# A change to a kernel

A Trainium2 kernel in raw Bass. Each change is traced through the code before it is run; then its result is given, and at the end why.

## The inputs

From the reference program:

~~~python
kernel_name = 'mk_adaln_d1_jaxref_r8_f9d887'
~~~

The reference program's inputs, by name, type and shape:

~~~text
L0_attn_x: float32 [4, 1024, 256]
L0_attn_Wq: float32 [256, 256]
L0_attn_Wk: float32 [256, 64]
L0_attn_Wv: float32 [256, 64]
L0_attn_Wout: float32 [256, 256]
L0_ffn_gate_w: float32 [64, 256]
L0_ffn_gate_bias: float32 [64]
L0_ffn_w1: float32 [64, 64, 256]
L0_ffn_w2: float32 [64, 256, 64]
L0_ffn_shared_up: float32 [256, 256]
L0_ffn_shared_down: float32 [256, 256]
L0_c: float32 [4, 256]
L0_wmod: float32 [256, 1536]
~~~

## The kernel

This version passes the check below. Parts that the changes do not touch are left out, as marked.

~~~python
from contextlib import ExitStack
import numpy as np
import concourse.bass as bass
from concourse import mybir
F32 = mybir.dt.float32
BF16 = mybir.dt.bfloat16
F32R = mybir.dt.float32r
ALU = mybir.AluOpType
ACT = mybir.ActivationFunctionType
AX = mybir.AxisListType
P = 128
B, T, C = 4, 1024, 256
NT = T // P
CK = C // P
NH, NKV, HD = 16, 4, 16
G = NH // NKV
NQK = NH + NKV
QKV = (NH + 2 * NKV) * HD
HALF = HD // 2
PARTS = 6
KS = PARTS * HD
E, NG, TOPG, TOPK = 64, 8, 4, 6
EG = E // NG
EI = 64
SH = 256
RSF = 2.5
TH = 512
NTH = T // TH
TPH = TH // P
NSH = SH // P
NCH = E * EI // P
NQ = NSH + NCH
RING = 4
UNROLL = RING
FREE = 2
MODS = (0, 1, 3, 4)
TURNS = NCH // UNROLL
assert TURNS == NT
STEPS = NTH * NKV * NT
MASKED, SENTINEL, CHOSEN = -3.0e38, -3.2e38, 3.0e38
LN_EPS, RMS_EPS, SUM_EPS = 1e-5, 1e-6, 1e-20
def hold(eng, held, sem, value):
    eng.wait_ge(sem, value)
    eng.sem_inc(held, 1)
class Chain:
    def __init__(self, eng, sem, held, base=0, row=None, per=0):
        self.eng, self.sem, self.held, self.base, self.row, self.per = eng, sem, held, base, row, per
        self.n = 0
    def add(self, ins):
        ins.then_inc(self.sem, 1)
        self.n += 1
    def settle(self, apart=False):
        k = self.base + self.n
        if self.row is not None:
            k = self.row * self.per + k
        if apart:
            hold(self.eng, self.held, self.sem, k)
        else:
            self.eng.wait_ge(self.sem, k)
    def step(self, ins, apart=False):
        self.add(ins)
        self.settle(apart)
NP = NT // 2
ENC_ROW = NTH * NKV - 1 + TPH
NORM_GROUPS = ((0, TPH), (TPH, TPH + 2), (TPH + 2, NT))
NORM_STEPS = (47, 51)
DVE_ROW = 112
POOL_ROW = 3
DVE_TILE = 13
POOL_TILE = 5
PASSES = ((0, 0), (0, 1), (1, 0))
def tile_of(per, n, k=0):
    return n * per + (per + k)
def half_of(q, g):
    return q * NTH + (g + 1 + NTH)
def half_before(q, g):
    return q * NTH + (g + 1)
def adaln_layer(nc, x, cT, wmod, wq, wk, wv, wout, gate_w, gate_bias, w1, w2, up, down, cos, sin,
                eye, before, out):
    wT = nc.dram_tensor("gate_weights_T", [E, T], F32, kind="Internal").ap()
    with ExitStack() as ctx:
        def sb(name, shape, dt=F32):
            return ctx.enter_context(nc.sbuf_tensor(name, shape, dt))
        def sb_under(name, shape, dt=F32):
            with nc.sbuf_tensor(name, shape, dt) as t:
                return t
        def sem(name):
            return ctx.enter_context(nc.semaphore(name))
        psum = ctx.enter_context(nc.psum_tensor("psum", [P, 8, 512], F32))
        ident = sb("ident", [P, P])
        ident_b = sb("ident_b", [P, P], BF16)
        cos_sb, sin_sb = sb("cos_sb", [P, NT, HALF]), sb("sin_sb", [P, NT, HALF])
        before_sb = sb("before_sb", [P, NG, NG])
        bias_sb = sb("bias_sb", [P, E])
        wqkv_parts = sb("wqkv_parts", [P, 2, CK, QKV], F32R)
        wout_sb = sb("wout_sb", [P, NKV, C])
        gate_parts = sb("gate_parts", [P, 2, CK, E], F32R)
        minus_half = sb("minus_half", [P, NT])
        c_sb = sb("c_sb", [P, CK, B])
        silu = sb("silu", [P, CK, B])
        modcol = sb("modcol", [P, len(MODS) * CK, B])
        modrow = sb("modrow", [P, 2, B, C])
        xs = sb("xs", [P, B * NT, C])
# ... lines 104 to 109 left out
        h1_parts = sb("h1_parts", [P, 2, CK, P], F32R)
        ssq = sb("ssq", [P, 2])
        rrms = sb("rrms", [P, 2])
        qk = sb("qk", [P, NQK * HD])
# ... lines 114 to 117 left out
        QT = sb("QT", [KS, NH, T], BF16)
        KT = sb("KT", [KS, NKV, T], BF16)
# ... lines 120 to 136 left out
        VW = E + 2
# ... lines 138 to 145 left out
        wmod_sb = flat[:, 0:CK * 6 * C].rearrange("p (k n) -> p k n", k=CK)
        siluB = flat[:, CK * 6 * C:CK * 6 * C + CK * B * P].rearrange("p (k b n) -> p k b n", k=CK, b=B)
        rowtmp = enc_flat[:, 0:2 * B * C]
        wqkv_full = enc_flat[:, 2 * B * C:2 * B * C + CK * QKV].rearrange("p (k n) -> p k n", k=CK)
        gate_full = enc_flat[:, 2 * B * C + CK * QKV:2 * B * C + CK * (QKV + E)].rearrange("p (k n) -> p k n", k=CK)
# ... lines 151 to 157 left out
        squares = o_den
        exp_T = tmp_all[:, :, :].rearrange("p a t -> p (a t)")[0:E, 0:T].rearrange("p (h t) -> p h t", h=2)
        wT_sb = tmp_all[:, :, :].rearrange("p a t -> p (a t)")[0:E, 0:T]
        x_loaded = sem("x_loaded")
        w_loaded = sem("w_loaded")
        wmod_loaded = sem("wmod_loaded")
        zeros_set = sem("zeros_set")
        dve_chain = sem("dve_chain")
        tile_chain = sem("tile_chain")
        stat_chain = sem("stat_chain")
        pool_chain = sem("pool_chain")
        pool_tile_chain = sem("pool_tile_chain")
        pool_stat_chain = sem("pool_stat_chain")
        held = sem("held")
        held_pool = sem("held_pool")
        held_sp = sem("held_sp")
        held_pe = sem("held_pe")
        consts_set = sem("consts_set")
        silu_exp = sem("silu_exp")
        silu_ready = sem("silu_ready")
        mod_cols = sem("mod_cols")
        mod_rows = sem("mod_rows")
        mod_done = sem("mod_done")
        mods_set = sem("mods_set")
        p_stats = sem("p_stats")
        p_rstd = sem("p_rstd")
# ... lines 184 to 190 left out
        p_rrms = sem("p_rrms")
        p_parts = sem("p_parts")
        p_qrep = sem("p_qrep")
        p_krep = sem("p_krep")
        p_stackT = sem("p_stackT")
        p_copied = sem("p_copied")
# ... lines 197 to 232 left out
        block = ctx.enter_context(nc.Block())
        def rows(eng, row):
            with eng.Fori(0, B - 1) as b:
                row(b, True)
            row(B - 1, False)
        def loads_before(b, i, slot):
            return b * TURNS + i if slot < 2 else b * (TURNS + 1) + i + 1
        @block.sync
        def _(sp):
            sp.dma_start(c_sb[:, :, :], cT.rearrange("(k p) b -> p k b", p=P)).then_inc(wmod_loaded, 16)
            sp.dma_start(wmod_sb, wmod.rearrange("(k p) n -> p k n", p=P)).then_inc(wmod_loaded, 16)
            sp.dma_start(xs[:, 0:NT, :], x[0:T, :].rearrange("(t p) c -> p t c", p=P)).then_inc(x_loaded, 16)
            sp.dma_start(ident[:, :], eye).then_inc(w_loaded, 16)
            sp.dma_start(wqkv_full[:, :, 0:C], wq.rearrange("(k p) n -> p k n", p=P)).then_inc(w_loaded, 16)
            sp.dma_start(wqkv_full[:, :, C:C + 64], wk.rearrange("(k p) n -> p k n", p=P)).then_inc(w_loaded, 16)
            sp.dma_start(wqkv_full[:, :, C + 64:QKV], wv.rearrange("(k p) n -> p k n", p=P)).then_inc(w_loaded, 16)
            sp.dma_start(gate_full, gate_w.rearrange("(k p) e -> p k e", p=P)).then_inc(w_loaded, 16)
            sp.dma_start(cos_sb[:, :, :], cos.rearrange("(t p) f -> p t f", p=P)).then_inc(w_loaded, 16)
            sp.dma_start(sin_sb[:, :, :], sin.rearrange("(t p) f -> p t f", p=P)).then_inc(w_loaded, 16)
            sp.dma_start(before_sb[:, :, :], before.unsqueeze(0).broadcast_to([P, NG, NG])).then_inc(w_loaded, 16)
            sp.dma_start(bias_sb[:, :], gate_bias.unsqueeze(0).broadcast_to([P, E])).then_inc(w_loaded, 16)
            sp.wait_ge(zeros_set, 1)
            wo = wout.rearrange("(k g h) c -> g h k c", k=NKV, g=G)
            for g in range(G):
                sp.dma_start(wout_sb[32 * g:32 * g + HD, :, :], wo[g]).then_inc(w_loaded, 16)
            sp.dma_start(xs[:, NT:B * NT, :], x[T:B * T, :].rearrange("(t p) c -> p t c", p=P)).then_inc(x_loaded, 16)
            def row(b, more):
                hold(sp, held_sp, w2_lo, b * NQ + FREE)
                for q in range(NSH):
                    sp.dma_start(w1_ring[:, q + 2, :, :],
                                 up[:, q * P:(q + 1) * P].rearrange("(k p) n -> p k n", p=P)
                                 ).then_inc(chunk_loaded[q + 2], 16)
                    sp.dma_start(w2_ring[:, q + 2, :], down[q * P:(q + 1) * P, :]).then_inc(chunk_loaded[q + 2], 16)
                hold(sp, held_sp, wT_copied, b + 1)
                sp.dma_start(wT, wT_sb).then_inc(wT_stored, 16)
                hold(sp, held_sp, wT_stored, b * 16 + 16)
                with sp.Fori(0, TURNS) as i:
                    for j in range(UNROLL):
                        hold(sp, held_sp, w2_lo, b * NQ + i * UNROLL + (NSH + j - RING + 1 + FREE))
                        hold(sp, held_sp, weighted, b * (2 * NCH) + i * (2 * UNROLL) + (2 * j + 2))
                        for k in range(2):
                            src = wT[bass.ds(i * 2 * UNROLL + (2 * j + k), 1), :].broadcast_to([EI, T])
                            sp.dma_start(gw_ring[EI * k:EI * k + EI, j, :], src).then_inc(gw_loaded[j], 16)
                        sp.dma_start(w1_ring[:, j, :, :],
                                     w1[:, bass.ds(i * UNROLL * P + j * P, P)].rearrange("(k p) n -> p k n", p=P)
                                     ).then_inc(chunk_loaded[j], 16)
                        sp.dma_start(w2_ring[:, j, :], w2[bass.ds(i * UNROLL * P + j * P, P), :]
                                     ).then_inc(chunk_loaded[j], 16)
                for h in range(2):
                    hold(sp, held_sp, row_done, b * 2 + (h + 1))
                    n = NT // 2
                    sp.dma_start(out[bass.ds(b * T + h * (T // 2), T // 2), :].rearrange("(t p) c -> p t c", p=P),
                                 xs[:, bass.ds(b * NT + h * n, n), :]).then_inc(stored, 16)
            rows(sp, row)
            hold(sp, held_sp, stored, B * 32)
        @block.tensor
        def _(pe):
            def psum_b(k):
                return psum[:, k, :].bitcast(BF16)
            pe.wait_ge(wmod_loaded, 32)
            pe.wait_ge(silu_ready, 1)
            for m, mod in enumerate(MODS):
                for k in range(CK):
                    o = psum[:, 0, (m * CK + k) * B:(m * CK + k + 1) * B]
                    for c in range(CK):
                        mm = pe.matmul(o, wmod_sb[:, c, mod * C + k * P:mod * C + (k + 1) * P], silu[:, c, :],
                                       start=(c == 0), stop=(c == CK - 1))
            mm.then_inc(mod_cols, 1)
            for r, mod in enumerate((2, 5)):
                for b in range(B):
                    o = psum[:, 1 + r * 2 + b // 2, (b % 2) * C:(b % 2 + 1) * C]
                    for c in range(CK):
                        mm = pe.matmul(o, siluB[:, c, b, :], wmod_sb[:, c, mod * C:(mod + 1) * C],
                                       start=(c == 0), stop=(c == CK - 1))
            mm.then_inc(mod_rows, 1)
            pe.wait_ge(w_loaded, 16 * 13)
            pe.wait_ge(consts_set, 1)
            pe.wait_ge(mod_done, 1)
            pe.sem_inc(chunk_used, FREE)
            pe.sem_inc(h_psum, NTH)
            pe.sem_inc(p_xnT, 1)
            pe.sem_inc(p_qkv, 1)
            pe.sem_inc(p_stackT, 3)
            def transpose_x(n):
                pe.wait_ge(p_xn, tile_of(1, n, 1))
                pe.wait_ge(p_mod, tile_of(1, n))
                for k in range(CK):
                    mm = pe.transpose(psum[:, 2, k * P:(k + 1) * P], xn1[:, k * P:(k + 1) * P], ident[:, :])
                mm.then_inc(p_xnT, 1)
            def project(n):
                pe.wait_ge(p_h, tile_of(1, n, 1))
                pe.wait_ge(p_copied, tile_of(3, n))
                for k in range(CK):
                    for a, c in PASSES:
                        mm = pe.matmul(psum[:, 3, 0:QKV], h1_parts[:, a, k, :], wqkv_parts[:, c, k, :],
                                       start=(k == 0 and (a, c) == PASSES[0]),
                                       stop=(k == CK - 1 and (a, c) == PASSES[-1]))
                mm.then_inc(p_qkv, 1)
            def transpose_stack(bank, heads):
                for i, h in enumerate(heads):
                    mm = pe.transpose(psum_b(bank)[0:KS, i * P:(i + 1) * P],
                                      stack[:, h, :, :].rearrange("p a d -> p (a d)"), ident_b[:, :])
                mm.then_inc(p_stackT, 1)
            def transpose_low(n):
                pe.wait_ge(p_parts, tile_of(1, n, 1))
                pe.wait_ge(p_qrep, tile_of(1, n, 1))
                transpose_stack(3, range(0, 8))
            def transpose_high(n, more):
                pe.wait_ge(p_copied, tile_of(3, n, 1))
                transpose_stack(3, range(8, NH))
                pe.wait_ge(p_krep, tile_of(1, n, 1))
                if more:
                    pe.wait_ge(p_mod, tile_of(1, n + 1, 1))
                transpose_stack(2, range(NH, NQK))
            transpose_x(0)
            with pe.Fori(0, NT - 1) as i:
                project(i)
                transpose_x(i + 1)
                transpose_low(i)
                transpose_high(i, True)
            project(NT - 1)
            transpose_low(NT - 1)
            transpose_high(NT - 1, False)
            def row(b, more):
                def logits(st, pair):
                    th, kv, s = st // (NKV * NT), st // NT % NKV, st % NT
                    n = 2 * st + pair
                    if n == 2:
                        pe.wait_ge(bank_read, b * (NT // 2) + 2)
                    if n >= 3:
                        pe.wait_ge(exp_done, b * 2 * STEPS + (n - 2))
                    for k in range(2):
                        mm = pe.matmul(psum[:, 2 * (n % 3) + k, :], KT[:, kv, s * P:(s + 1) * P],
                                       QT[:, kv * G + 2 * pair + k, th * TH:(th + 1) * TH], start=True, stop=True)
                    mm.then_inc(logits_ready, 1)
                def attend(st):
                    kv, s = st // NT % NKV, st % NT
# ... lines 370 to 374 left out
                    for g in range(G):
                        mm = pe.matmul(psum[32 * g:32 * g + 32, 6, :], V1[:, s, kv, :], probs[:, st % 3, g, :],
                                       start=(s == 0), stop=(s == NT - 1))
                    mm.then_inc(pv_done, 1)
                def project_out(i, kvs):
                    bank, col = (7, (i % 2) * C) if i < TPH else (i - TPH, 0)
# ... lines 381 to 506 left out
        def _(act):
            act.wait_ge(wmod_loaded, 32)
            act.activation(silu[:, :, :], c_sb[:, :, :], ACT.Exp, scale=-1.0).then_inc(silu_exp, 1)
            act.sem_inc(p_mod, 1)
            act.sem_inc(p_squares, 2)
# ... lines 512 to 515 left out
            act.sem_inc(hid_hi, NTH)
            def modulate_tile(n):
                act.wait_ge(p_xnT, tile_of(1, n, 1))
                act.wait_ge(p_qkv, tile_of(1, n))
                for k in range(CK):
                    for o in (h1_full[:, k, :], h1_parts[:, 0, k, :]):
                        a = act.activation(o, psum[:, 2, k * P:(k + 1) * P], ACT.Identity,
                                           bias=curmod1[:, k:k + 1], scale=curmod1[:, k + CK:k + CK + 1])
                a.then_inc(p_mod, 1)
            def square(n, i):
                act.wait_ge(p_qkv, tile_of(1, n, 1))
                act.activation(V1[:, bass.ds(i, 1), :, 0:HD].squeeze(1),
                               psum[:, 3, NQK * HD:QKV].rearrange("p (k d) -> p k d", k=NKV),
                               ACT.Copy).then_inc(p_v, 1)
                act.wait_ge(p_squares, tile_of(2, n))
                act.activation(squares[:, 0:NH * HD], psum[:, 3, 0:NH * HD], ACT.Square,
                               accum_out=ssq[:, 0:1]).then_inc(p_squares, 1)
                act.activation(squares[:, NH * HD:NQK * HD], psum[:, 3, NH * HD:NQK * HD], ACT.Square,
                               accum_out=ssq[:, 1:2]).then_inc(p_squares, 1)
            def replicate(n):
                act.wait_ge(p_parts, tile_of(1, n, 1))
                for src, dst in ((0, 1), (0, 3), (5, 2)):
                    a = act.activation(stack[:, 0:NH, dst, :], stack[:, 0:NH, src, :], ACT.Copy)
                a.then_inc(p_qrep, 1)
            def copy_stack(n, k, dst, bank):
                act.wait_ge(p_stackT, tile_of(3, n, k))
                h = dst.shape[1]
                act.activation(dst, psum[:, bank, :].bitcast(BF16)[0:KS, 0:h * P].rearrange("p (h t) -> p h t", h=h),
                               ACT.Copy).then_inc(p_copied, 1)
            def copy_low(n, i):
                copy_stack(n, 1, QT[:, 0:8, bass.ds(i * P, P)], 3)
            def copy_high(n, i):
                copy_stack(n, 2, QT[:, 8:16, bass.ds(i * P, P)], 3)
                copy_stack(n, 3, KT[:, :, bass.ds(i * P, P)], 2)
            modulate_tile(0)
            with act.Fori(0, NT - 1) as i:
                square(i, i)
                modulate_tile(i + 1)
                replicate(i)
                copy_low(i, i)
                copy_high(i, i)
            square(NT - 1, NT - 1)
            replicate(NT - 1)
            copy_low(NT - 1, NT - 1)
            copy_high(NT - 1, NT - 1)
            def row(b, more):
                def modulate_pair(p, bank):
                    act.wait_ge(xnT_ready, b * NP + (p + 1))
                    if p:
                        act.wait_ge(hT_ready, b * NP + min(p, 2))
                    for k in range(CK):
                        a = act.activation(h_full[p][:, k, :], psum[:, bank, 2 * k * P:2 * (k + 1) * P], ACT.Identity,
                                           bias=curmod2[:, k:k + 1], scale=curmod2[:, k + CK:k + CK + 1])
                    a.then_inc(h_modulated, 1)
                def expose(h):
                    act.wait_ge(logit_psum, b * 2 + (h + 1))
                    act.activation(exp_T[:, h, :], psum[0:E, 6 + h, :], ACT.Exp,
                                   scale=-1.0).then_inc(escore, 1)
# ... lines 574 to 649 left out
        def _(pool):
            pool.memset(wout_sb[:, :, :], 0.0).then_inc(zeros_set, 1)
            pool.memset(V1[:, :, :, HD:2 * HD], 1.0)
            pool.memset(minus_half[:, :], -0.5).then_inc(consts_set, 1)
            pool.wait_ge(consts_set, 1)
            pool.sem_inc(p_rstd, 1)
            pool.sem_inc(p_h, 1)
            pool.sem_inc(p_rrms, 1)
            pool.sem_inc(p_krep, 1)
            pool.sem_inc(w2_lo, FREE)
            def rstd_tile(n):
                ch = Chain(pool, pool_stat_chain, held_pool, 0, n, 1)
                hold(pool, held_pool, p_stats, tile_of(1, n, 1))
                ch.step(pool.tensor_scalar(rstd1[:, :], mv1[:, 1:2], LN_EPS, None, ALU.add))
                pool.tensor_tensor(rstd1[:, :], rstd1[:, :], minus_half[:, 0:1], ALU.pow).then_inc(p_rstd, 1)
            def lo_tile(n):
                hold(pool, held_pool, p_mod, tile_of(1, n, 1))
                pool.tensor_tensor(h1_parts[:, 1, :, :], h1_full[:, :, :], h1_parts[:, 0, :, :],
                                   ALU.subtract).then_inc(p_h, 1)
            def rms_tile(n):
                ch = Chain(pool, pool_tile_chain, held_pool, 0, n, POOL_TILE)
                hold(pool, held_pool, p_squares, tile_of(2, n, 2))
                ch.add(pool.tensor_scalar(rrms[:, 0:1], ssq[:, 0:1], 1.0 / (NH * HD), RMS_EPS, ALU.mult, ALU.add))
                ch.step(pool.tensor_scalar(rrms[:, 1:2], ssq[:, 1:2], 1.0 / (NKV * HD), RMS_EPS, ALU.mult, ALU.add))
                ch.step(pool.tensor_tensor(rrms[:, :], rrms[:, :], minus_half[:, 0:2], ALU.pow), apart=True)
                pool.tensor_scalar(rrms[:, 0:1], rrms[:, 0:1], HD ** -0.5, None, ALU.mult).then_inc(p_rrms, 1)
                return ch.n
            def keys_tile(n):
                ch = Chain(pool, pool_tile_chain, held_pool, 3, n, POOL_TILE)
                hold(pool, held_pool, p_parts, tile_of(1, n, 1))
                for src, dst in ((0, 2), (0, 4)):
                    ch.add(pool.tensor_copy(stack[:, NH:NQK, dst, :], stack[:, NH:NQK, src, :]))
                ch.settle(apart=True)
                pool.tensor_copy(stack[:, NH:NQK, 1, :], stack[:, NH:NQK, 5, :]).then_inc(p_krep, 1)
                assert 3 + ch.n == POOL_TILE
            rstd_tile(0)
            lo_tile(0)
            with pool.Fori(0, NT - 1) as i:
                rms_tile(i)
                rstd_tile(i + 1)
                lo_tile(i + 1)
                keys_tile(i)
            rms_tile(NT - 1)
            keys_tile(NT - 1)
            def row(b, more):
                ch = Chain(pool, pool_chain, held_pool, 0, b, POOL_ROW)
                for g, (lo, hi) in enumerate(NORM_GROUPS):
                    hold(pool, held_pool, stats_ready, b * 3 + (g + 1))
                    r = rstd2[:, lo:hi]
                    ch.step(pool.tensor_scalar(r, mv2[:, lo:hi, 1], LN_EPS, None, ALU.add))
                    pool.tensor_tensor(r, r, minus_half[:, lo:hi], ALU.pow).then_inc(rstd_ready, 1)
                assert ch.n == POOL_ROW
                def split_w1(hslot, slot, q):
                    hold(pool, held_pool, w1_hi, q + 1)
                    pool.tensor_tensor(w1_parts[:, 1, hslot, :, :], w1_ring[:, slot, :, :], w1_parts[:, 0, hslot, :, :],
                                       ALU.subtract).then_inc(w1_lo, 1)
                def split_w2(hslot, slot, q):
                    hold(pool, held_pool, w2_hi, q + 1)
                    pool.tensor_tensor(w2_parts[:, 1, hslot, :], w2_ring[:, slot, :], w2_parts[:, 0, hslot, :],
                                       ALU.subtract).then_inc(w2_lo, 1)
                nxt = b * NT + NT
                if more:
                    rstd_tile(nxt)
                split_w1(0, 2, b * NQ)
                split_w1(1, 3, b * NQ + 1)
                split_w2(0, 2, b * NQ)
                if more:
                    lo_tile(nxt)
                split_w2(1, 3, b * NQ + 1)
                split_w1(0, 0, b * NQ + NSH)
                def turn(i, second, first):
                    n = nxt + i
                    for j in range(UNROLL):
                        q = b * NQ + i * UNROLL + (NSH + j)
                        if j < UNROLL - 1 or not (isinstance(i, int) and i == TURNS - 1):
                            split_w1((j + 1) % 2, (j + 1) % RING, q + 1)
                        split_w2(j % 2, j, q)
                        if second and j == 0:
                            rms_tile(n)
                        if first and j == 1:
                            rstd_tile(n + 1)
                        if second and j == 2:
                            keys_tile(n)
                        if first and j == 3:
                            lo_tile(n + 1)
                with pool.Fori(0, TURNS - 1) as i:
                    turn(i, more, more)
                turn(TURNS - 1, more, False)
            rows(pool, row)
        @block.vector
        def _(dve):
# ... lines 741 to 749 left out
            su.step(dve.tensor_scalar(silu[:, :, :], silu[:, :, :], 1.0, None, ALU.add))
            su.step(dve.reciprocal(silu[:, :, :], silu[:, :, :]))
            su.step(dve.tensor_tensor(silu[:, :, :], silu[:, :, :], c_sb[:, :, :], ALU.mult))
            su.add(dve.tensor_copy(siluB.rearrange("p k b n -> p (k b) n"),
                                   silu[:, :, :].rearrange("p k b -> p (k b)").unsqueeze(2).broadcast_to([P, CK * B, P])))
            su.settle()
            dve.sem_inc(silu_ready, 1)
            dve.wait_ge(w_loaded, 16 * 13)
            su.add(dve.tensor_copy(ident_b[:, :], ident[:, :]))
            su.add(dve.tensor_copy(wqkv_parts[:, 0, :, :], wqkv_full))
            su.step(dve.tensor_copy(gate_parts[:, 0, :, :], gate_full))
            su.add(dve.tensor_tensor(wqkv_parts[:, 1, :, :], wqkv_full, wqkv_parts[:, 0, :, :], ALU.subtract))
            su.add(dve.tensor_tensor(gate_parts[:, 1, :, :], gate_full, gate_parts[:, 0, :, :], ALU.subtract))
            dve.wait_ge(mod_cols, 1)
            su.step(dve.tensor_copy(modcol[:, :, :].rearrange("p m b -> p (m b)"), psum[:, 0, 0:len(MODS) * CK * B]))
            for m in (1, 3):
                v = modcol[:, m * CK:(m + 1) * CK, :]
                su.add(dve.tensor_scalar(v, v, 1.0, None, ALU.add))
            dve.wait_ge(mod_rows, 1)
            for r in range(2):
                row = modrow[:, r, :, :].rearrange("p b c -> p (b c)")
                half = rowtmp[:, r * B * C:(r + 1) * B * C]
                for a, n in ((0, half.shape[1] // 2), (1, half.shape[1] // 2)):
                    hs, rs = half[:, a * n:(a + 1) * n], row[:, a * n:(a + 1) * n]
                    g = psum[:, 1 + 2 * r + a, :]
                    su.step(dve.tensor_scalar(hs, g, 0.0, 2.0, ALU.is_ge, ALU.mult))
                    su.step(dve.tensor_scalar(hs, hs, -1.0, None, ALU.add))
                    su.step(dve.tensor_tensor(rs, hs, g, ALU.mult))
                    su.step(dve.scalar_tensor_tensor(out=rs, in0=rs, scalar=0.25, in1=hs, op0=ALU.max, op1=ALU.mult))
            dve_setup = su.n
            dve.sem_inc(mod_done, 1)
            def stats_tile(n, b=None):
                ch = Chain(dve, stat_chain, held, 0, n, 2)
                hold(dve, held, p_xn, tile_of(1, n))
                ch.add(dve.bn_stats(stats1[:, :], xs[:, bass.ds(n, 1), :].squeeze(1)))
                if b is not None:
                    hold(dve, held, p_mod, tile_of(1, n))
                    dve.tensor_copy(curmod1[:, :], modcol[:, 0:2 * CK, bass.ds(b, 1)].squeeze(2)).then_inc(mods_set, 1)
                ch.settle(apart=True)
                ch.step(dve.bn_aggr(mv1[:, :], stats1[:, :]))
                if b is not None:
                    dve.wait_ge(mods_set, b + 1)
                dve.sem_inc(p_stats, 1)
            def normalise_tile(n):
                dve.wait_ge(p_rstd, tile_of(1, n, 1))
                dve.wait_ge(p_xnT, tile_of(1, n))
                dve.tensor_scalar(xn1[:, :], xs[:, bass.ds(n, 1), :].squeeze(1), mv1[:, 0:1], rstd1[:, 0:1],
                                  ALU.subtract, ALU.mult).then_inc(p_xn, 1)
            def rotate_tile(n, i):
                ch = Chain(dve, tile_chain, held, 0, n, DVE_TILE)
                dve.wait_ge(p_rrms, tile_of(1, n, 1))
                ch.add(dve.tensor_scalar(qk[:, 0:NH * HD], psum[:, 3, 0:NH * HD], rrms[:, 0:1], None, ALU.mult))
                ch.step(dve.tensor_scalar(qk[:, NH * HD:NQK * HD], psum[:, 3, NH * HD:NQK * HD], rrms[:, 1:2], None,
                                          ALU.mult))
                v = qk[:, :].rearrange("p (h d) -> p h d", h=NQK)
                cs = cos_sb[:, bass.ds(i, 1), :].broadcast_to([P, NQK, HALF])
                sn = sin_sb[:, bass.ds(i, 1), :].broadcast_to([P, NQK, HALF])
                for r, (part, tab) in enumerate(((0, cs), (1, sn), (1, cs), (0, sn))):
                    ch.add(dve.tensor_tensor(rope[r][:, :, :], v[:, :, part * HALF:(part + 1) * HALF], tab, ALU.mult))
                return ch
            def split_tile(n):
                ch = Chain(dve, tile_chain, held, 6, n, DVE_TILE)
                ch.settle()
                ch.add(dve.tensor_tensor(rot[:, :, 0:HALF], rope[0][:, :, :], rope[1][:, :, :], ALU.subtract))
                ch.step(dve.tensor_tensor(rot[:, :, HALF:HD], rope[2][:, :, :], rope[3][:, :, :], ALU.add))
                dve.wait_ge(p_stackT, tile_of(3, n))
                ch.step(dve.tensor_copy(stack[:, :, 0, :], rot[:, :, :]))
                ch.step(dve.tensor_tensor(rest[:, :, :], rot[:, :, :], stack[:, :, 0, :], ALU.subtract))
                ch.step(dve.tensor_copy(stack[:, :, 5, :], rest[:, :, :]))
                ch.add(dve.tensor_tensor(stack[:, 0:NH, 4, :], rest[:, 0:NH, :], stack[:, 0:NH, 5, :], ALU.subtract))
                ch.step(dve.tensor_tensor(stack[:, NH:NQK, 3, :], rest[:, NH:NQK, :], stack[:, NH:NQK, 5, :],
                                          ALU.subtract))
                dve.sem_inc(p_parts, 1)
                assert 6 + ch.n == DVE_TILE
            dve.wait_ge(x_loaded, 32)
            stats_tile(0, 0)
            normalise_tile(0)
            with dve.Fori(0, NT - 1) as i:
                rotate_tile(i, i)
                stats_tile(i + 1)
                normalise_tile(i + 1)
                split_tile(i)
            rotate_tile(NT - 1, NT - 1)
            split_tile(NT - 1)
            def row(b, more):
                ch = Chain(dve, dve_chain, held, dve_setup, b, DVE_ROW)
                def xrow(i):
                    return xs[:, bass.ds(b * NT + i, 1), :].squeeze(1)
                def divide(u):
# ... lines 839 to 844 left out
                    for a in range(0, TH, w):
                        ch.step(dve.reciprocal(o_den[:, a:a + w], o_den[:, a:a + w]))
                        dve.tensor_tensor(encT[:, kv, th * TH + a:th * TH + a + w], o_sb[:, u % 2, a:a + w],
                                          o_den[:, a:a + w], ALU.mult).then_inc(enc_ready, 1)
                def add_out(i):
                    bank, col = (7, (i % 2) * C) if i < TPH else (i - TPH, 0)
                    dve.wait_ge(y_psum, b * NT + (i + 1))
                    dve.tensor_tensor(gated_y[:, i % 2, :], psum[:, bank, col:col + C],
                                      modrow[:, 0, bass.ds(b, 1), :].squeeze(1), ALU.mult).then_inc(y_read, 1)
                    dve.wait_ge(y_read, b * NT + (i + 1))
                    ch.add(dve.tensor_tensor(xrow(i), xrow(i), gated_y[:, i % 2, :], ALU.add))
                def norm_stats(lo, hi):
                    ch.settle(apart=True)
                    for i in range(lo, hi):
# ... lines 859 to 1023 left out
def kernel(L0_attn_x, L0_attn_Wq, L0_attn_Wk, L0_attn_Wv, L0_attn_Wout, L0_ffn_gate_w, L0_ffn_gate_bias,
# ... lines 1025 to 1027 left out
    cos, sin = _rotary_tables()
# ... lines 1029 to 1045 left out
    args = [nc.dram_tensor(k, v.shape, mybir.dt.from_np(v.dtype), kind="ExternalInput").ap()
            for k, v in arrays.items()]
    args.append(nc.dram_tensor("out", (B * T, C), F32, kind="ExternalOutput").ap())
# ... lines 1049 to 1052 left out
~~~

## The check

Each version is built for the chip and then run in the instruction-level simulator with its race detector on. The run must end, and the outputs must be finite and agree with the reference within bounds. A version can fail by a data race, a semaphore race, a deadlock, NaN or inf, wrong values, a read of memory that it has not written, or a refusal by the build. The simulator fills memory that was never written with NaN and refuses most reads of bytes that still belong to an earlier tile.

## Change 1, to the kernel above

~~~diff
--- before.py
+++ after.py
@@ -67,7 +67,9 @@
 DVE_ROW = 112
 POOL_ROW = 3
 DVE_TILE = 13
-POOL_TILE = 5
+POOL_RMS, POOL_KEYS = 3, 2
+EARLY = 2 * C
+QKV_BANKS = (3, 4)
 PASSES = ((0, 0), (0, 1), (1, 0))
 def tile_of(per, n, k=0):
     return n * per + (per + k)
@@ -159,14 +161,19 @@
         exp_T = tmp_all[:, :, :].rearrange("p a t -> p (a t)")[0:E, 0:T].rearrange("p (h t) -> p h t", h=2)
         wT_sb = tmp_all[:, :, :].rearrange("p a t -> p (a t)")[0:E, 0:T]
         x_loaded = sem("x_loaded")
+        x_rest_loaded = sem("x_rest_loaded")
+        tables_loaded = sem("tables_loaded")
         w_loaded = sem("w_loaded")
         wmod_loaded = sem("wmod_loaded")
+        wmod_rest_loaded = sem("wmod_rest_loaded")
+        qkv_w_loaded = sem("qkv_w_loaded")
         zeros_set = sem("zeros_set")
         dve_chain = sem("dve_chain")
         tile_chain = sem("tile_chain")
         stat_chain = sem("stat_chain")
         pool_chain = sem("pool_chain")
-        pool_tile_chain = sem("pool_tile_chain")
+        pool_rms_chain = sem("pool_rms_chain")
+        pool_keys_chain = sem("pool_keys_chain")
         pool_stat_chain = sem("pool_stat_chain")
         held = sem("held")
         held_pool = sem("held_pool")
@@ -177,7 +184,10 @@
         silu_ready = sem("silu_ready")
         mod_cols = sem("mod_cols")
         mod_rows = sem("mod_rows")
-        mod_done = sem("mod_done")
+        mod_rows_copied = sem("mod_rows_copied")
+        mod_cols_copied = sem("mod_cols_copied")
+        siluB_ready = sem("siluB_ready")
+        qkv_w_split = sem("qkv_w_split")
         mods_set = sem("mods_set")
         p_stats = sem("p_stats")
         p_rstd = sem("p_rstd")
@@ -239,23 +249,25 @@
             return b * TURNS + i if slot < 2 else b * (TURNS + 1) + i + 1
         @block.sync
         def _(sp):
+            wm = wmod.rearrange("(k p) n -> p k n", p=P)
             sp.dma_start(c_sb[:, :, :], cT.rearrange("(k p) b -> p k b", p=P)).then_inc(wmod_loaded, 16)
-            sp.dma_start(wmod_sb, wmod.rearrange("(k p) n -> p k n", p=P)).then_inc(wmod_loaded, 16)
             sp.dma_start(xs[:, 0:NT, :], x[0:T, :].rearrange("(t p) c -> p t c", p=P)).then_inc(x_loaded, 16)
-            sp.dma_start(ident[:, :], eye).then_inc(w_loaded, 16)
-            sp.dma_start(wqkv_full[:, :, 0:C], wq.rearrange("(k p) n -> p k n", p=P)).then_inc(w_loaded, 16)
-            sp.dma_start(wqkv_full[:, :, C:C + 64], wk.rearrange("(k p) n -> p k n", p=P)).then_inc(w_loaded, 16)
-            sp.dma_start(wqkv_full[:, :, C + 64:QKV], wv.rearrange("(k p) n -> p k n", p=P)).then_inc(w_loaded, 16)
+            sp.dma_start(wmod_sb[:, :, 0:EARLY], wm[:, :, 0:EARLY]).then_inc(wmod_loaded, 16)
+            sp.dma_start(ident[:, :], eye).then_inc(qkv_w_loaded, 16)
+            sp.dma_start(wqkv_full[:, :, 0:C], wq.rearrange("(k p) n -> p k n", p=P)).then_inc(qkv_w_loaded, 16)
+            sp.dma_start(wqkv_full[:, :, C:C + 64], wk.rearrange("(k p) n -> p k n", p=P)).then_inc(qkv_w_loaded, 16)
+            sp.dma_start(wqkv_full[:, :, C + 64:QKV], wv.rearrange("(k p) n -> p k n", p=P)).then_inc(qkv_w_loaded, 16)
+            sp.dma_start(cos_sb[:, :, :], cos.rearrange("(t p) f -> p t f", p=P)).then_inc(tables_loaded, 16)
+            sp.dma_start(sin_sb[:, :, :], sin.rearrange("(t p) f -> p t f", p=P)).then_inc(tables_loaded, 16)
+            sp.dma_start(wmod_sb[:, :, EARLY:6 * C], wm[:, :, EARLY:6 * C]).then_inc(wmod_rest_loaded, 16)
             sp.dma_start(gate_full, gate_w.rearrange("(k p) e -> p k e", p=P)).then_inc(w_loaded, 16)
-            sp.dma_start(cos_sb[:, :, :], cos.rearrange("(t p) f -> p t f", p=P)).then_inc(w_loaded, 16)
-            sp.dma_start(sin_sb[:, :, :], sin.rearrange("(t p) f -> p t f", p=P)).then_inc(w_loaded, 16)
             sp.dma_start(before_sb[:, :, :], before.unsqueeze(0).broadcast_to([P, NG, NG])).then_inc(w_loaded, 16)
             sp.dma_start(bias_sb[:, :], gate_bias.unsqueeze(0).broadcast_to([P, E])).then_inc(w_loaded, 16)
             sp.wait_ge(zeros_set, 1)
             wo = wout.rearrange("(k g h) c -> g h k c", k=NKV, g=G)
             for g in range(G):
                 sp.dma_start(wout_sb[32 * g:32 * g + HD, :, :], wo[g]).then_inc(w_loaded, 16)
-            sp.dma_start(xs[:, NT:B * NT, :], x[T:B * T, :].rearrange("(t p) c -> p t c", p=P)).then_inc(x_loaded, 16)
+            sp.dma_start(xs[:, NT:B * NT, :], x[T:B * T, :].rearrange("(t p) c -> p t c", p=P)).then_inc(x_rest_loaded, 16)
             def row(b, more):
                 hold(sp, held_sp, w2_lo, b * NQ + FREE)
                 for q in range(NSH):
@@ -289,25 +301,25 @@
         def _(pe):
             def psum_b(k):
                 return psum[:, k, :].bitcast(BF16)
-            pe.wait_ge(wmod_loaded, 32)
-            pe.wait_ge(silu_ready, 1)
-            for m, mod in enumerate(MODS):
-                for k in range(CK):
-                    o = psum[:, 0, (m * CK + k) * B:(m * CK + k + 1) * B]
-                    for c in range(CK):
-                        mm = pe.matmul(o, wmod_sb[:, c, mod * C + k * P:mod * C + (k + 1) * P], silu[:, c, :],
-                                       start=(c == 0), stop=(c == CK - 1))
-            mm.then_inc(mod_cols, 1)
-            for r, mod in enumerate((2, 5)):
+            def mod_columns(mods):
+                for m in mods:
+                    for k in range(CK):
+                        o = psum[:, 0, (m * CK + k) * B:(m * CK + k + 1) * B]
+                        for c in range(CK):
+                            lo = MODS[m] * C + k * P
+                            mm = pe.matmul(o, wmod_sb[:, c, lo:lo + P], silu[:, c, :],
+                                           start=(c == 0), stop=(c == CK - 1))
+                mm.then_inc(mod_cols, 1)
+            def mod_gate(r, mod):
                 for b in range(B):
-                    o = psum[:, 1 + r * 2 + b // 2, (b % 2) * C:(b % 2 + 1) * C]
+                    o = psum[:, b // 2, (b % 2) * C:(b % 2 + 1) * C]
                     for c in range(CK):
                         mm = pe.matmul(o, siluB[:, c, b, :], wmod_sb[:, c, mod * C:(mod + 1) * C],
                                        start=(c == 0), stop=(c == CK - 1))
-            mm.then_inc(mod_rows, 1)
-            pe.wait_ge(w_loaded, 16 * 13)
-            pe.wait_ge(consts_set, 1)
-            pe.wait_ge(mod_done, 1)
+                mm.then_inc(mod_rows, 1)
+            pe.wait_ge(wmod_loaded, 32)
+            pe.wait_ge(silu_ready, 1)
+            mod_columns((0, 1))
             pe.sem_inc(chunk_used, FREE)
             pe.sem_inc(h_psum, NTH)
             pe.sem_inc(p_xnT, 1)
@@ -320,11 +332,13 @@
                     mm = pe.transpose(psum[:, 2, k * P:(k + 1) * P], xn1[:, k * P:(k + 1) * P], ident[:, :])
                 mm.then_inc(p_xnT, 1)
             def project(n):
+                pe.wait_ge(p_copied, tile_of(3, n))
+                project_into(n, 3)
+            def project_into(n, bank):
                 pe.wait_ge(p_h, tile_of(1, n, 1))
-                pe.wait_ge(p_copied, tile_of(3, n))
                 for k in range(CK):
                     for a, c in PASSES:
-                        mm = pe.matmul(psum[:, 3, 0:QKV], h1_parts[:, a, k, :], wqkv_parts[:, c, k, :],
+                        mm = pe.matmul(psum[:, bank, 0:QKV], h1_parts[:, a, k, :], wqkv_parts[:, c, k, :],
                                        start=(k == 0 and (a, c) == PASSES[0]),
                                        stop=(k == CK - 1 and (a, c) == PASSES[-1]))
                 mm.then_inc(p_qkv, 1)
@@ -333,10 +347,10 @@
                     mm = pe.transpose(psum_b(bank)[0:KS, i * P:(i + 1) * P],
                                       stack[:, h, :, :].rearrange("p a d -> p (a d)"), ident_b[:, :])
                 mm.then_inc(p_stackT, 1)
-            def transpose_low(n):
+            def transpose_low(n, bank=3):
                 pe.wait_ge(p_parts, tile_of(1, n, 1))
                 pe.wait_ge(p_qrep, tile_of(1, n, 1))
-                transpose_stack(3, range(0, 8))
+                transpose_stack(bank, range(0, 8))
             def transpose_high(n, more):
                 pe.wait_ge(p_copied, tile_of(3, n, 1))
                 transpose_stack(3, range(8, NH))
@@ -344,15 +358,35 @@
                 if more:
                     pe.wait_ge(p_mod, tile_of(1, n + 1, 1))
                 transpose_stack(2, range(NH, NQK))
+            def project_ahead(n):
+                if n >= 2:
+                    pe.wait_ge(p_parts, tile_of(1, n - 1))
+                project_into(n, QKV_BANKS[n % 2])
+            pe.wait_ge(qkv_w_loaded, 64)
             transpose_x(0)
-            with pe.Fori(0, NT - 1) as i:
-                project(i)
-                transpose_x(i + 1)
-                transpose_low(i)
-                transpose_high(i, True)
-            project(NT - 1)
-            transpose_low(NT - 1)
-            transpose_high(NT - 1, False)
+            pe.wait_ge(qkv_w_split, 1)
+            project_ahead(0)
+            transpose_x(1)
+            for i in range(NT):
+                if i + 1 < NT:
+                    project_ahead(i + 1)
+                if i == 0:
+                    pe.wait_ge(wmod_rest_loaded, 16)
+                    mod_columns((2, 3))
+                    pe.wait_ge(siluB_ready, 1)
+                    pe.wait_ge(mod_cols_copied, 2)
+                    mod_gate(0, 2)
+                if i == 2:
+                    pe.wait_ge(mod_rows_copied, 1)
+                    mod_gate(1, 5)
+                if i + 2 < NT:
+                    transpose_x(i + 2)
+                pe.wait_ge(p_copied, tile_of(3, i))
+                transpose_low(i, 5)
+                transpose_stack(6, range(8, NH))
+                pe.wait_ge(p_krep, tile_of(1, i, 1))
+                transpose_stack(7, range(NH, NQK))
+            pe.wait_ge(w_loaded, 16 * 7)
             def row(b, more):
                 def logits(st, pair):
                     th, kv, s = st // (NKV * NT), st // NT % NKV, st % NT
@@ -522,15 +556,16 @@
                         a = act.activation(o, psum[:, 2, k * P:(k + 1) * P], ACT.Identity,
                                            bias=curmod1[:, k:k + 1], scale=curmod1[:, k + CK:k + CK + 1])
                 a.then_inc(p_mod, 1)
-            def square(n, i):
+            def square(n, i, bank=3):
                 act.wait_ge(p_qkv, tile_of(1, n, 1))
                 act.activation(V1[:, bass.ds(i, 1), :, 0:HD].squeeze(1),
-                               psum[:, 3, NQK * HD:QKV].rearrange("p (k d) -> p k d", k=NKV),
+                               psum[:, bank, NQK * HD:QKV].rearrange("p (k d) -> p k d", k=NKV),
                                ACT.Copy).then_inc(p_v, 1)
                 act.wait_ge(p_squares, tile_of(2, n))
-                act.activation(squares[:, 0:NH * HD], psum[:, 3, 0:NH * HD], ACT.Square,
+                act.wait_ge(p_rrms, tile_of(1, n))
+                act.activation(squares[:, 0:NH * HD], psum[:, bank, 0:NH * HD], ACT.Square,
                                accum_out=ssq[:, 0:1]).then_inc(p_squares, 1)
-                act.activation(squares[:, NH * HD:NQK * HD], psum[:, 3, NH * HD:NQK * HD], ACT.Square,
+                act.activation(squares[:, NH * HD:NQK * HD], psum[:, bank, NH * HD:NQK * HD], ACT.Square,
                                accum_out=ssq[:, 1:2]).then_inc(p_squares, 1)
             def replicate(n):
                 act.wait_ge(p_parts, tile_of(1, n, 1))
@@ -547,17 +582,28 @@
             def copy_high(n, i):
                 copy_stack(n, 2, QT[:, 8:16, bass.ds(i * P, P)], 3)
                 copy_stack(n, 3, KT[:, :, bass.ds(i * P, P)], 2)
+            def copy_gate(r):
+                act.wait_ge(mod_rows, r + 1)
+                for h in range(2):
+                    a = act.activation(modrow[:, r, 2 * h:2 * h + 2, :],
+                                       psum[:, h, :].rearrange("p (b c) -> p b c", b=2), ACT.Copy)
+                a.then_inc(mod_rows_copied, 1)
             modulate_tile(0)
-            with act.Fori(0, NT - 1) as i:
-                square(i, i)
-                modulate_tile(i + 1)
+            square(0, 0, QKV_BANKS[0])
+            modulate_tile(1)
+            for i in range(NT):
+                if i + 1 < NT:
+                    square(i + 1, i + 1, QKV_BANKS[(i + 1) % 2])
+                if i == 0:
+                    copy_gate(0)
+                if i == 2:
+                    copy_gate(1)
+                if i + 2 < NT:
+                    modulate_tile(i + 2)
                 replicate(i)
-                copy_low(i, i)
-                copy_high(i, i)
-            square(NT - 1, NT - 1)
-            replicate(NT - 1)
-            copy_low(NT - 1, NT - 1)
-            copy_high(NT - 1, NT - 1)
+                copy_stack(i, 1, QT[:, 0:8, i * P:(i + 1) * P], 5)
+                copy_stack(i, 2, QT[:, 8:16, i * P:(i + 1) * P], 6)
+                copy_stack(i, 3, KT[:, :, i * P:(i + 1) * P], 7)
             def row(b, more):
                 def modulate_pair(p, bank):
                     act.wait_ge(xnT_ready, b * NP + (p + 1))
@@ -666,31 +712,37 @@
                 hold(pool, held_pool, p_mod, tile_of(1, n, 1))
                 pool.tensor_tensor(h1_parts[:, 1, :, :], h1_full[:, :, :], h1_parts[:, 0, :, :],
                                    ALU.subtract).then_inc(p_h, 1)
-            def rms_tile(n):
-                ch = Chain(pool, pool_tile_chain, held_pool, 0, n, POOL_TILE)
+            def rms_tile(n, ahead=False):
+                ch = Chain(pool, pool_rms_chain, held_pool, 0, n, POOL_RMS)
                 hold(pool, held_pool, p_squares, tile_of(2, n, 2))
+                if ahead:
+                    hold(pool, held_pool, tile_chain, (n - 1) * DVE_TILE + 2)
                 ch.add(pool.tensor_scalar(rrms[:, 0:1], ssq[:, 0:1], 1.0 / (NH * HD), RMS_EPS, ALU.mult, ALU.add))
                 ch.step(pool.tensor_scalar(rrms[:, 1:2], ssq[:, 1:2], 1.0 / (NKV * HD), RMS_EPS, ALU.mult, ALU.add))
                 ch.step(pool.tensor_tensor(rrms[:, :], rrms[:, :], minus_half[:, 0:2], ALU.pow), apart=True)
                 pool.tensor_scalar(rrms[:, 0:1], rrms[:, 0:1], HD ** -0.5, None, ALU.mult).then_inc(p_rrms, 1)
-                return ch.n
+                assert ch.n == POOL_RMS
             def keys_tile(n):
-                ch = Chain(pool, pool_tile_chain, held_pool, 3, n, POOL_TILE)
+                ch = Chain(pool, pool_keys_chain, held_pool, 0, n, POOL_KEYS)
                 hold(pool, held_pool, p_parts, tile_of(1, n, 1))
                 for src, dst in ((0, 2), (0, 4)):
                     ch.add(pool.tensor_copy(stack[:, NH:NQK, dst, :], stack[:, NH:NQK, src, :]))
                 ch.settle(apart=True)
                 pool.tensor_copy(stack[:, NH:NQK, 1, :], stack[:, NH:NQK, 5, :]).then_inc(p_krep, 1)
-                assert 3 + ch.n == POOL_TILE
+                assert ch.n == POOL_KEYS
             rstd_tile(0)
             lo_tile(0)
-            with pool.Fori(0, NT - 1) as i:
-                rms_tile(i)
-                rstd_tile(i + 1)
-                lo_tile(i + 1)
+            rstd_tile(1)
+            rms_tile(0)
+            lo_tile(1)
+            for i in range(NT):
+                if i + 2 < NT:
+                    rstd_tile(i + 2)
+                if i + 1 < NT:
+                    rms_tile(i + 1, True)
+                if i + 2 < NT:
+                    lo_tile(i + 2)
                 keys_tile(i)
-            rms_tile(NT - 1)
-            keys_tile(NT - 1)
             def row(b, more):
                 ch = Chain(pool, pool_chain, held_pool, 0, b, POOL_ROW)
                 for g, (lo, hi) in enumerate(NORM_GROUPS):
@@ -750,34 +802,15 @@
             su.step(dve.tensor_scalar(silu[:, :, :], silu[:, :, :], 1.0, None, ALU.add))
             su.step(dve.reciprocal(silu[:, :, :], silu[:, :, :]))
             su.step(dve.tensor_tensor(silu[:, :, :], silu[:, :, :], c_sb[:, :, :], ALU.mult))
-            su.add(dve.tensor_copy(siluB.rearrange("p k b n -> p (k b) n"),
-                                   silu[:, :, :].rearrange("p k b -> p (k b)").unsqueeze(2).broadcast_to([P, CK * B, P])))
             su.settle()
             dve.sem_inc(silu_ready, 1)
-            dve.wait_ge(w_loaded, 16 * 13)
-            su.add(dve.tensor_copy(ident_b[:, :], ident[:, :]))
-            su.add(dve.tensor_copy(wqkv_parts[:, 0, :, :], wqkv_full))
-            su.step(dve.tensor_copy(gate_parts[:, 0, :, :], gate_full))
-            su.add(dve.tensor_tensor(wqkv_parts[:, 1, :, :], wqkv_full, wqkv_parts[:, 0, :, :], ALU.subtract))
-            su.add(dve.tensor_tensor(gate_parts[:, 1, :, :], gate_full, gate_parts[:, 0, :, :], ALU.subtract))
-            dve.wait_ge(mod_cols, 1)
-            su.step(dve.tensor_copy(modcol[:, :, :].rearrange("p m b -> p (m b)"), psum[:, 0, 0:len(MODS) * CK * B]))
-            for m in (1, 3):
-                v = modcol[:, m * CK:(m + 1) * CK, :]
-                su.add(dve.tensor_scalar(v, v, 1.0, None, ALU.add))
-            dve.wait_ge(mod_rows, 1)
-            for r in range(2):
-                row = modrow[:, r, :, :].rearrange("p b c -> p (b c)")
-                half = rowtmp[:, r * B * C:(r + 1) * B * C]
-                for a, n in ((0, half.shape[1] // 2), (1, half.shape[1] // 2)):
-                    hs, rs = half[:, a * n:(a + 1) * n], row[:, a * n:(a + 1) * n]
-                    g = psum[:, 1 + 2 * r + a, :]
-                    su.step(dve.tensor_scalar(hs, g, 0.0, 2.0, ALU.is_ge, ALU.mult))
-                    su.step(dve.tensor_scalar(hs, hs, -1.0, None, ALU.add))
-                    su.step(dve.tensor_tensor(rs, hs, g, ALU.mult))
-                    su.step(dve.scalar_tensor_tensor(out=rs, in0=rs, scalar=0.25, in1=hs, op0=ALU.max, op1=ALU.mult))
-            dve_setup = su.n
-            dve.sem_inc(mod_done, 1)
+            def take_columns(mods, which):
+                dve.wait_ge(mod_cols, which)
+                lo, hi = mods[0] * CK * B, (mods[-1] + 1) * CK * B
+                su.step(dve.tensor_copy(modcol[:, :, :].rearrange("p m b -> p (m b)")[:, lo:hi], psum[:, 0, lo:hi]))
+                dve.sem_inc(mod_cols_copied, 1)
+                v = modcol[:, mods[1] * CK:(mods[1] + 1) * CK, :]
+                su.step(dve.tensor_scalar(v, v, 1.0, None, ALU.add))
             def stats_tile(n, b=None):
                 ch = Chain(dve, stat_chain, held, 0, n, 2)
                 hold(dve, held, p_xn, tile_of(1, n))
@@ -795,11 +828,11 @@
                 dve.wait_ge(p_xnT, tile_of(1, n))
                 dve.tensor_scalar(xn1[:, :], xs[:, bass.ds(n, 1), :].squeeze(1), mv1[:, 0:1], rstd1[:, 0:1],
                                   ALU.subtract, ALU.mult).then_inc(p_xn, 1)
-            def rotate_tile(n, i):
+            def rotate_tile(n, i, bank=3):
                 ch = Chain(dve, tile_chain, held, 0, n, DVE_TILE)
                 dve.wait_ge(p_rrms, tile_of(1, n, 1))
-                ch.add(dve.tensor_scalar(qk[:, 0:NH * HD], psum[:, 3, 0:NH * HD], rrms[:, 0:1], None, ALU.mult))
-                ch.step(dve.tensor_scalar(qk[:, NH * HD:NQK * HD], psum[:, 3, NH * HD:NQK * HD], rrms[:, 1:2], None,
+                ch.add(dve.tensor_scalar(qk[:, 0:NH * HD], psum[:, bank, 0:NH * HD], rrms[:, 0:1], None, ALU.mult))
+                ch.step(dve.tensor_scalar(qk[:, NH * HD:NQK * HD], psum[:, bank, NH * HD:NQK * HD], rrms[:, 1:2], None,
                                           ALU.mult))
                 v = qk[:, :].rearrange("p (h d) -> p h d", h=NQK)
                 cs = cos_sb[:, bass.ds(i, 1), :].broadcast_to([P, NQK, HALF])
@@ -821,16 +854,40 @@
                                           ALU.subtract))
                 dve.sem_inc(p_parts, 1)
                 assert 6 + ch.n == DVE_TILE
-            dve.wait_ge(x_loaded, 32)
+            take_columns((0, 1), 1)
+            dve.wait_ge(x_loaded, 16)
             stats_tile(0, 0)
+            dve.wait_ge(qkv_w_loaded, 64)
+            su.step(dve.tensor_copy(wqkv_parts[:, 0, :, :], wqkv_full))
             normalise_tile(0)
-            with dve.Fori(0, NT - 1) as i:
-                rotate_tile(i, i)
-                stats_tile(i + 1)
-                normalise_tile(i + 1)
+            su.add(dve.tensor_tensor(wqkv_parts[:, 1, :, :], wqkv_full, wqkv_parts[:, 0, :, :], ALU.subtract))
+            su.add(dve.tensor_copy(ident_b[:, :], ident[:, :]))
+            su.settle()
+            dve.sem_inc(qkv_w_split, 1)
+            stats_tile(1)
+            normalise_tile(1)
+            su.step(dve.tensor_copy(siluB.rearrange("p k b n -> p (k b) n"),
+                                    silu[:, :, :].rearrange("p k b -> p (k b)").unsqueeze(2).broadcast_to([P, CK * B, P])))
+            dve.sem_inc(siluB_ready, 1)
+            dve.wait_ge(tables_loaded, 32)
+            take_columns((2, 3), 2)
+            for i in range(NT):
+                if i + 2 < NT:
+                    stats_tile(i + 2)
+                    normalise_tile(i + 2)
+                rotate_tile(i, i, QKV_BANKS[i % 2])
                 split_tile(i)
-            rotate_tile(NT - 1, NT - 1)
-            split_tile(NT - 1)
+            dve.wait_ge(mod_rows_copied, 2)
+            g = modrow[:, :, :, :].rearrange("p r b c -> p (r b c)")
+            su.step(dve.tensor_scalar(rowtmp, g, 0.0, 2.0, ALU.is_ge, ALU.mult))
+            su.step(dve.tensor_scalar(rowtmp, rowtmp, -1.0, None, ALU.add))
+            su.step(dve.tensor_tensor(g, rowtmp, g, ALU.mult))
+            su.step(dve.scalar_tensor_tensor(out=g, in0=g, scalar=0.25, in1=rowtmp, op0=ALU.max, op1=ALU.mult))
+            dve.wait_ge(w_loaded, 16 * 7)
+            su.step(dve.tensor_copy(gate_parts[:, 0, :, :], gate_full))
+            su.step(dve.tensor_tensor(gate_parts[:, 1, :, :], gate_full, gate_parts[:, 0, :, :], ALU.subtract))
+            dve.wait_ge(x_rest_loaded, 16)
+            dve_setup = su.n
             def row(b, more):
                 ch = Chain(dve, dve_chain, held, dve_setup, b, DVE_ROW)
                 def xrow(i):
~~~

### Trace

1. Hunks in order.
- Constants: POOL_TILE becomes POOL_RMS 3 and POOL_KEYS 2; EARLY = 512; QKV_BANKS = (3, 4).
- Semaphores: loads split over `x_loaded`, `x_rest_loaded`, `tables_loaded`, `w_loaded`, `wmod_loaded`, `wmod_rest_loaded`, `qkv_w_loaded`; pool chain split in two; `mod_done` replaced by `mod_rows_copied`, `mod_cols_copied`, `siluB_ready`, `qkv_w_split`.
- SP: reordered DMAs, `wmod_sb` in two parts.
- PE: modulation in pieces on banks 0 and 1; unrolled prologue, projections on 3/4, stack transposes on 5, 6, 7.
- ACT: `square` takes a bank and waits on `p_rrms`; new `copy_gate`; unrolled order.
- Pool: `rms_tile(n, ahead)` waits on `tile_chain`; new order.
- DVE: `take_columns`, two tiles ahead, sign clamp and gate split after the loop.

2. Load counts. `qkv_w_loaded`: ident, wq, wk, wv = 64, waited as 64. `tables_loaded`: cos, sin = 32. `w_loaded`: gate, before, bias, four wout = 7, waited as 16*7. `wmod_loaded`: c and early wmod = 32. Each wait is for the whole total. MODS[0], MODS[1] are 0 and 1, so the first columns read wmod 0..511, exactly EARLY. Mods 2, 3, 4, 5 are read after `wmod_rest_loaded` 16.

3. Does PE read V1's ones, or another constant, without `consts_set`? Pool executes `pool.wait_ge(consts_set, 1)` before any `p_h` increment, and `project_into` waits on `p_h`. That order is kept transitively. `ident_b` is settled before `qkv_w_split`; `ident` is covered by 64.

4. Bank 0. `mod_columns((0,1))` writes columns 0..15; DVE copies them, then waits. The second call writes 16..31 with only `wmod_rest_loaded` in front, but PE passed `qkv_w_split` earlier, which DVE raises after `take_columns((0, 1), 1)`. No collision. `mod_gate(0, 2)` clears banks 0 and 1 after `mod_cols_copied` 2, so both column reads are over. `mod_gate(1, 5)` waits for `mod_rows_copied` 1, raised by the second copy on ScalarE's strict FIFO. Each column group finishes before the next start flag, so clearing the bank's bits loses no partial sum.

5. Projection banks. Tile 0 bank 3, tile 1 bank 4, tile 2 bank 3. `project_ahead(2)` waits `p_parts` 2. The existing wait n+2 for tile n requires one initial credit (its line is left out), so 2 means split of tile 0 is done. That follows rotate(0), the last bank 3 reader; ACT's reads precede `p_rrms`. Tile 7 waits for 7: split 5 done, bank 4 free. ACT squares tile n before Pool raises `p_rrms` and DVE reads the bank, so those two readers never meet.

6. Stack banks. At i = 0, `p_copied` 3 is the initial credit. At i = 3 it is 12: three credits plus nine copies, so 5, 6, 7 are read. At i = 7 it is 24. ACT reads bank 5 while PE fills 6: different banks. `stack` is rewritten by split(n) only after `p_stackT` 3n+3, all three transposes of n-1.

7. Single buffers under deeper lookahead. h1: modulate(n) waits `p_qkv` n+1, projection n-1 done, which implies lo_tile(n-1). xn1: normalise(n) waits `p_xnT` n+1. mv1: stats(n) holds `p_xn` n+1, so normalise(n-1) is finished. Bank 2: transpose_x(n) waits `p_mod` n+1.

8. Could square(n+1) overwrite `ssq` while Pool reads tile n? The new `act.wait_ge(p_rrms, tile_of(1, n))` closes it. Could Pool overwrite `rrms` under rotate(n-1)? The hold is `(n - 1) * DVE_TILE + 2`: n = 1 gives 2, n = 2 gives 15, n = 7 gives 80. Both readers of `rrms` are the first two increments of the tile. In the row phase, project(n) waits `p_copied` 3n+3, which puts tile n-1 wholly behind.

9. Pool chains: rms adds 1, steps to 2 and 3; n = 1 waits 5 and 6. Keys add 2; n = 1 waits 4. Row tiles start at n = 8: rms values 26 and 27 follow from 24. Consistent.

10. Deadlock, first trips. PE: tx0, proj0, tx1, proj1, columns, gate0, tx2, stack0. ACT: mod0, sq0, mod1, sq1, gate0, mod2, rep0. Pool: rstd0, lo0, rstd1, rms0, lo1, rstd2, rms1, lo2, keys0. DVE: norm0, split weights, norm1, siluB, columns2, norm2, rotate0, split0. proj1 needs lo1, which needs mod1 and tx1, both earlier. gate0 needs siluB and columns2; columns2 needs only PE's columns. rms1 needs rotate0, after norm2, after rstd2: earlier on Pool. proj2 needs split0 and lo2. Middle, i = 2: proj3 needs split1 and lo3; lo3 follows rms2, which needs rotate1. gate1 needs copy_gate(0). Last: i = 7 has no lookahead and finishes stack7. No cycle.

11. DVE tail. `g` and `rowtmp` are each 2048 elements, each operation settled before the next; sign, magnitude, max 0.25 and sign again match the old arithmetic. `modrow` is complete at `mod_rows_copied` 2. `gate_full` has its own columns beyond rowtmp and is read after 16*7. `dve_setup` is taken from `su.n` after all additions, so the row base follows. DVE waits `x_rest_loaded` before any later-row statistics.

12. Row start without `mod_done`. PE's first logits write banks 0, 1. ACT's copy_gate(1) at i = 2 precedes copies that PE awaited through `p_copied` 24. Banks 2 and 3 were last read before their `p_copied` or `p_parts` successors. QT and KT of tile 7 need a wait in the row; that part is left out, and it was needed before too.

13. Lifetime of `flat` and `enc_flat`: wmod_sb and siluB now live to i = 2, gate_full past the loop. Does a tile-pipeline buffer share those bytes? The declarations and several views are left out, so this stays open. Later ACT users start after copy_gate(1), which implies PE finished with wmod; Pool's row starts after keys_tile(7), behind the same work; DVE waits for both gate copies. Only an unseen alias used inside the prologue could fault.

14. Weighing. No printed line gives a fault. The riskiest new access is `rrms` rewritten one tile ahead, closed by the `tile_chain` hold, with `ssq` closed by the `p_rrms` wait. Unseen aliasing of the setup weights is the remaining risk, and could show as a data race, a refused read or wrong values. The forecast is a pass.

Verdict before the run: it passes the check (chance of passing: 77 in 100).

### Result

The version passed the check.

## Why change 1 passed

A near version failed with a semaphore race:

~~~text
SemaphoreRace: DVE (I-6480) waits for semaphore $101 w_loaded >= 32, which can be met by SP (I-59) (incremented it to 16), SP (I-60) (incremented it to 32) and also by SP (I-68) (incremented it to 128), SP (I-69) (incremented it to 144): on hardware the wait may pass after either.
~~~

From that version to this one (the hunks that bear on the fault; 2 others are left out):

~~~diff
--- before.py
+++ after.py
@@ -162,4 +162,6 @@
         wT_sb = tmp_all[:, :, :].rearrange("p a t -> p (a t)")[0:E, 0:T]
         x_loaded = sem("x_loaded")
+        x_rest_loaded = sem("x_rest_loaded")
+        tables_loaded = sem("tables_loaded")
         w_loaded = sem("w_loaded")
         wmod_loaded = sem("wmod_loaded")
@@ -256,6 +258,6 @@
             sp.dma_start(wqkv_full[:, :, C:C + 64], wk.rearrange("(k p) n -> p k n", p=P)).then_inc(qkv_w_loaded, 16)
             sp.dma_start(wqkv_full[:, :, C + 64:QKV], wv.rearrange("(k p) n -> p k n", p=P)).then_inc(qkv_w_loaded, 16)
-            sp.dma_start(cos_sb[:, :, :], cos.rearrange("(t p) f -> p t f", p=P)).then_inc(w_loaded, 16)
-            sp.dma_start(sin_sb[:, :, :], sin.rearrange("(t p) f -> p t f", p=P)).then_inc(w_loaded, 16)
+            sp.dma_start(cos_sb[:, :, :], cos.rearrange("(t p) f -> p t f", p=P)).then_inc(tables_loaded, 16)
+            sp.dma_start(sin_sb[:, :, :], sin.rearrange("(t p) f -> p t f", p=P)).then_inc(tables_loaded, 16)
             sp.dma_start(wmod_sb[:, :, EARLY:6 * C], wm[:, :, EARLY:6 * C]).then_inc(wmod_rest_loaded, 16)
             sp.dma_start(gate_full, gate_w.rearrange("(k p) e -> p k e", p=P)).then_inc(w_loaded, 16)
@@ -266,5 +268,5 @@
             for g in range(G):
                 sp.dma_start(wout_sb[32 * g:32 * g + HD, :, :], wo[g]).then_inc(w_loaded, 16)
-            sp.dma_start(xs[:, NT:B * NT, :], x[T:B * T, :].rearrange("(t p) c -> p t c", p=P)).then_inc(x_loaded, 16)
+            sp.dma_start(xs[:, NT:B * NT, :], x[T:B * T, :].rearrange("(t p) c -> p t c", p=P)).then_inc(x_rest_loaded, 16)
             def row(b, more):
                 hold(sp, held_sp, w2_lo, b * NQ + FREE)
@@ -385,5 +387,5 @@
                 pe.wait_ge(p_krep, tile_of(1, i, 1))
                 transpose_stack(7, range(NH, NQK))
-            pe.wait_ge(w_loaded, 16 * 9)
+            pe.wait_ge(w_loaded, 16 * 7)
             def row(b, more):
                 def logits(st, pair):
@@ -868,5 +870,5 @@
                                     silu[:, :, :].rearrange("p k b -> p (k b)").unsqueeze(2).broadcast_to([P, CK * B, P])))
             dve.sem_inc(siluB_ready, 1)
-            dve.wait_ge(w_loaded, 16 * 2)
+            dve.wait_ge(tables_loaded, 32)
             take_columns((2, 3), 2)
             for i in range(NT):
@@ -882,8 +884,8 @@
             su.step(dve.tensor_tensor(g, rowtmp, g, ALU.mult))
             su.step(dve.scalar_tensor_tensor(out=g, in0=g, scalar=0.25, in1=rowtmp, op0=ALU.max, op1=ALU.mult))
-            dve.wait_ge(w_loaded, 16 * 9)
+            dve.wait_ge(w_loaded, 16 * 7)
             su.step(dve.tensor_copy(gate_parts[:, 0, :, :], gate_full))
             su.step(dve.tensor_tensor(gate_parts[:, 1, :, :], gate_full, gate_parts[:, 0, :, :], ALU.subtract))
-            dve.wait_ge(x_loaded, 32)
+            dve.wait_ge(x_rest_loaded, 16)
             dve_setup = su.n
             def row(b, more):
~~~

The easiest place to break was the split loading: cos and sin are needed before the first rotation, while later loads are still in flight. `tables_loaded` receives only those two DMAs, 2 x 16 = 32, and `dve.wait_ge(tables_loaded, 32)` asks for all of it. `x_loaded` likewise has one DMA, waited as 16, and `w_loaded` has seven, waited as `16 * 7`.

In the near version cos and sin incremented `w_loaded` along with gate, before, bias and four wout loads: nine DMAs, 144. DVE waited for 32. The message says this can be met by I-59 and I-60 (16, 32) and also by I-68 and I-69 (128, 144), the last two of the nine. So later loads could satisfy the wait before the tables had landed.

The rule is in the message and in the Trainium skill's DMA page: DMAs finish independently, and only the full count on a semaphore shows that all the data landed. The near version also waited for `x_loaded` 32 on a semaphore shared by both x loads; its earlier wait is not in the printed near diff, so a race there is likely at most (not run).

On a chip. No chip run of this version is shown, and a pass in the simulator leaves that open.

The trace in hindsight. The forecast was right. Step 2 decided the near version's risk: it recounted 64, 32, 16*7 and 32, and stated "Each wait is for the whole total". Step 11 added the wait for `x_rest_loaded`.

Step 14 ranked `rrms` as riskiest; its closure holds, since `(n - 1) * DVE_TILE + 2` gives 2, 15 and 80 for n = 1, 2, 7. The counts in steps 5, 6, 8 and 9 recompute to the same values.

Step 13 left aliasing of `flat` and `enc_flat` open, and step 12 rested partly on left-out row code. The pass settles both doubts for the checker only.

To carry over. When setup loads are split so that some are consumed early, add up every DMA increment on each semaphore and check that each wait counts every increment that is ordered neither after the wait nor after the increments it counts. A wait for part of the total that leaves out such an increment needs its own semaphore, or that increment has to be ordered after the wait or after the increments it counts, or the wait raised to the whole total.
